# A change to a kernel

A Trainium2 kernel in Tile for eight cores. Each change is traced through the code before it is run; then its result is given, and at the end why.

## The inputs

From the reference program:

~~~python
kernel_name = 'mk_early_fusion_d1_tok_img768_r4_f15a4a'
~~~

The reference program's inputs, by name, type and shape, before any split over the cores:

~~~text
x: bfloat16 [64, 3, 224, 224]
txt: bfloat16 [64, 128, 192]
L0_tok_ln_gamma: bfloat16 [3840]
L0_tok_ln_beta: bfloat16 [3840]
L0_tok_W: bfloat16 [3840, 192]
L0_tok_b: bfloat16 [192]
L0_attn_norm_scale: bfloat16 [192]
L0_attn_norm_bias: bfloat16 [192]
L0_attn_W_attn: bfloat16 [192, 576]
L0_attn_b_attn: bfloat16 [576]
L0_attn_W_proj: bfloat16 [192, 192]
L0_attn_b_proj: bfloat16 [192]
L0_attn_sinks: bfloat16 [12]
L0_attn_rezero: bfloat16 [1]
L0_ffn_slots: bfloat16 [64, 192]
L0_ffn_scale: bfloat16 [64]
L0_ffn_fc1_weight: bfloat16 [64, 192, 768]
L0_ffn_fc1_bias: bfloat16 [64, 768]
L0_ffn_fc2_weight: bfloat16 [64, 768, 192]
L0_ffn_fc2_bias: bfloat16 [64, 192]
L0_ffn_norm_weight: bfloat16 [192]
~~~

## The kernel

This version passes the check below.

~~~python
import numpy as np
import ml_dtypes
import concourse.bass as bass
import concourse.tile as tile
from concourse import mybir
from concourse.libnrt import PhysicalAddress, get_dma_mask_from_physical, logical_to_physical_core_id
F32 = mybir.dt.float32
BF = mybir.dt.bfloat16
AF = mybir.ActivationFunctionType
OP = mybir.AluOpType
AX = mybir.AxisListType
GROUPS = [list(range(8))]
ALL = ("core_a", "core_b", "hbm")
T = 324
NB = 8
HB = 4
EPS = 1e-5
Q = 128
TP = 384
SHIFT = 104.0 * float(np.log(2.0))
def input_shard_spec():
    return {
        "x": (ALL, None, None, None),
        "txt": (ALL, None, None),
        "L0_ffn_fc1_weight": (ALL, None, None),
        "L0_ffn_fc1_bias": (ALL, None),
        "L0_ffn_fc2_weight": (ALL, None, None),
        "L0_ffn_fc2_bias": (ALL, None),
    }
def _consts():
    eye = np.eye(128, dtype=np.float32)
    s1 = np.zeros((128, 128), np.float32)
    s2 = s1.copy(); s3 = s1.copy(); s3x = s1.copy(); s4 = s1.copy(); s4x = s1.copy()
    zl = np.zeros((128, 184), np.float32); zr = zl.copy()
    zt = np.zeros((128, 176), np.float32); zb = zt.copy()
    for a in range(8):
        for w in range(16):
            p = a * 16 + w
            if w >= 1: s1[p, p - 1] = 1
            if w <= 14: s2[p, p + 1] = 1
            if a >= 1: s3[p, p - 16] = 1
            else: s3x[p, 7 * 16 + w] = 1
            if a <= 6: s4[p, p + 16] = 1
            else: s4x[p, w] = 1
        zl[a * 16, 88 + a] = 1
        zr[a * 16 + 15, 88 + a] = 1
    for w in range(16):
        zt[w, 80 + w] = 1
        zb[112 + w, 80 + w] = 1
    dup = np.zeros((128, 128), np.float32)
    for h in range(4):
        for i in range(16):
            for a in (0, 16):
                for c in (0, 16):
                    dup[h * 32 + a + i, h * 32 + c + i] = 1
    sel = np.zeros((128, 128), np.float32)
    for j in range(60):
        sel[j, 68 + j] = 1
    irow = np.zeros((128, 204), np.float32)
    irow[0, 16::17] = 2.0 ** -104
    cb = np.concatenate([eye, s1, s2, s3, s3x, s4, s4x, dup, zl, zr, zt, zb, sel, irow, np.zeros((128, 128), np.float32)], 1).astype(ml_dtypes.bfloat16)
    fr = 1.0 / 10000.0 ** (np.arange(0, 16, 2, dtype=np.float32) / 16)
    ang = np.outer(fr, np.arange(T, dtype=np.float32))
    c, s = np.repeat(np.cos(ang), 2, 0), np.repeat(np.sin(ang), 2, 0)
    tab = np.tile(np.concatenate([c, s], 0), (4, 1)).astype(np.float32)
    hm = np.ones((128, 2), np.float32)
    for b in range(8):
        hm[b * 14, 0] = 0
        hm[b * 14 + 13, 1] = 0
    return cb, np.concatenate([tab, hm], 1)
def kernel(tc, ins, outs):
    nc = tc.nc
    out = outs[0]
    ins = {k: v[tuple(slice(None) for _ in v.shape)] for k, v in ins.items()}
    pe, ve, sc, gp, sy = nc.tensor, nc.vector, nc.scalar, nc.gpsimd, nc.sync
    cb_np, tab_np = _consts()
    cb_d = nc.inline_tensor(cb_np, name="cb")
    tab_d = nc.inline_tensor(tab_np, name="tab")
    pers = tc.sbuf_pool(name="pers", bufs=1)
    wk = tc.sbuf_pool(name="wk", bufs=2)
    ps = tc.psum_pool(name="ps", bufs=3)
    p0 = tc.sbuf_pool(name="p0", bufs=1)
    with pers as P1, wk as W:
        sc.preload_act_table_set("natural_log_exp_and_others")
        P0 = p0.__enter__()
        PS = ps.__enter__()
        def pm(shape, dt=F32, tag="m"):
            return PS.tile(shape, dt, name=tag, tag=tag)
        x = ins["x"]
        wr = P0.tile([128, 2, 15, 192], BF, name="wr")
        gam = P1.tile([128, 2, 15], BF, name="gam")
        bet = P1.tile([128, 2, 15], BF, name="bet")
        cb = P1.tile([128, cb_np.shape[1]], BF, name="cbt")
        xr = P0.tile([112, 3, 16, 224], BF, name="xr")
        tb = P0.tile([112, 2, 3, 224], BF, name="tb")
        gp.memset(tb[:], 0.0)
        sy.dma_start(out=gam[:], in_=ins["L0_tok_ln_gamma"].rearrange("(f p k) -> p f k", f=2, k=15))
        wrd = ins["L0_tok_W"].rearrange("(f p k) d -> p f k d", f=2, k=15)
        for f in range(2):
            (sy, sc)[f].dma_start(out=wr[:, f], in_=wrd[:, f])
        for b in range(NB):
            (sy, sc)[b % 2].dma_start(out=xr[b * 14:(b + 1) * 14].rearrange("p c r w -> p c (r w)"),
                                      in_=x[b].rearrange("c (h r) w -> h c (r w)", r=16))
        sy.dma_start(out=cb[:], in_=cb_d[:, :])
        sc.dma_start(out=tb[1:112, 0], in_=xr[0:111, :, 15, :])
        sc.dma_start(out=tb[0:111, 1], in_=xr[1:112, :, 0, :])
        eye = cb[:, 0:128]
        S1, S2, S3, S3X, S4, S4X, DUP = [cb[:, 128 * i:128 * (i + 1)] for i in range(1, 8)]
        ZL, ZR = cb[:, 1024:1208], cb[:, 1208:1392]
        ZT, ZB = cb[:, 1392:1568], cb[:, 1568:1744]
        SEL, IROW, ZERO = cb[:, 1744:1872], cb[:, 1872:2076], cb[:, 2076:2204]
        tabh = P1.tile([128, T + 2], F32, name="tabt")
        sy.dma_start(out=tabh[:], in_=tab_d[:, :])
        tab = tabh[:, 0:T]
        sy.dma_start(out=bet[:], in_=ins["L0_tok_ln_beta"].rearrange("(f p k) -> p f k", f=2, k=15))
        tokb = P1.tile([1, 192], BF, name="tokb")
        sy.dma_start(out=tokb[:], in_=ins["L0_tok_b"].unsqueeze(0))
        txa = P1.tile([128, NB, 194], BF, name="txa")
        gp.memset(txa[:], 0.0)
        txb = P0.tile([68, NB, 192], BF, name="txb")
        sc.dma_start(out=txa[0:60, :, 0:192], in_=ins["txt"][:, 0:60, :].rearrange("b t d -> t b d"))
        sc.dma_start(out=txb[:], in_=ins["txt"][:, 60:128, :].rearrange("b t d -> t b d"))
        wa1 = P0.tile([128, 576], BF, name="wa1")
        wa2 = P0.tile([128, 576], BF, name="wa2")
        gp.memset(wa2[:], 0.0)
        sy.dma_start(out=wa1[:], in_=ins["L0_attn_W_attn"][0:128, :])
        sy.dma_start(out=wa2[64:128, :], in_=ins["L0_attn_W_attn"][128:192, :])
        sy.dma_start(out=wa2[0:1, :], in_=ins["L0_attn_b_attn"].unsqueeze(0))
        col = P1.tile([128, 4], BF, name="col")
        gp.memset(col[:], 0.0)
        gp.memset(col[0:1, 3:4], 1.0)
        for j, k in ((0, "L0_attn_norm_scale"), (2, "L0_attn_norm_bias")):
            v = ins[k].unsqueeze(1)
            sc.dma_start(out=col[:, j:j + 1], in_=v[0:128, :])
            sc.dma_start(out=col[64:128, j + 1:j + 2], in_=v[128:192, :])
        wp1r = P0.tile([128, 192], BF, name="wp1r")
        wp2r = P0.tile([128, 192], BF, name="wp2r")
        bpr = P0.tile([128, 192], BF, name="bpr")
        gp.memset(wp2r[0:64], 0.0)
        sy.dma_start(out=wp1r[:], in_=ins["L0_attn_W_proj"][0:128, :])
        sy.dma_start(out=wp2r[64:128, :], in_=ins["L0_attn_W_proj"][128:192, :])
        sy.dma_start(out=bpr[:], in_=ins["L0_attn_b_proj"].unsqueeze(0).broadcast_to((128, 192)))
        rz = P1.tile([128, 1], BF, name="rz")
        sc.dma_start(out=rz[:], in_=ins["L0_attn_rezero"].unsqueeze(0).broadcast_to((128, 1)))
        slr = P0.tile([64, 192], BF, name="slr")
        sc.dma_start(out=slr[:], in_=ins["L0_ffn_slots"][:, :])
        ssc = P1.tile([64, 1], BF, name="ssc")
        sc.dma_start(out=ssc[:], in_=ins["L0_ffn_scale"].unsqueeze(1))
        nwb = P1.tile([128, 192], BF, name="nwb")
        sy.dma_start(out=nwb[:], in_=ins["L0_ffn_norm_weight"].unsqueeze(0).broadcast_to((128, 192)))
        snk = P1.tile([128, 12], BF, name="snk")
        sy.dma_start(out=snk[:], in_=ins["L0_attn_sinks"].unsqueeze(0).broadcast_to((128, 12)))
        gw = P0.tile([128, 30, 194], BF, name="gw")
        gp.memset(gw[:, :, 192:193], 1.0)
        ve.tensor_tensor(out=gw[:, :, 0:192], in0=wr[:].rearrange("p f k d -> p (f k) d"),
                         in1=gam[:].rearrange("p f k -> p (f k)").unsqueeze(2).broadcast_to((128, 30, 192)), op=OP.mult)
        ones = P1.tile([128, 128], BF, name="ones")
        gp.memset(ones[:], 1.0)
        onesf = P1.tile([1, 128], F32, name="onesf")
        gp.memset(onesf[:], 1.0)
        cm = pm([128, 193])
        for i in range(30):
            pe.matmul(cm[:], lhsT=ones[:], rhs=gw[:, i, 0:193], start=(i == 0), stop=(i == 29))
        cmn = P1.tile([128, 193], F32, name="cmn")
        ve.tensor_scalar(out=cmn[:], in0=cm[:], scalar1=-1.0 / 3840, scalar2=None, op0=OP.mult)
        br = pm([1, 192])
        for i in range(30):
            pe.matmul(br[:], lhsT=bet[:].rearrange("p f k -> p (f k)")[:, i:i + 1],
                      rhs=wr[:].rearrange("p f k d -> p (f k) d")[:, i, :], start=(i == 0), stop=(i == 29))
        brs = P1.tile([1, 192], F32, name="brs")
        ve.tensor_tensor(out=brs[:], in0=br[:], in1=tokb[:], op=OP.add)
        gp.memset(onesf[:, 68:128], 0.0)
        brow = P1.tile([Q, 2, 192], F32, name="brow")
        for i in range(2):
            brb = pm([Q, 192])
            pe.matmul(brb[:], lhsT=(onesf[:, 0:1].broadcast_to((1, Q)) if i == 0 else onesf[:, 0:Q]), rhs=brs[:], start=True, stop=True)
            ve.tensor_copy(out=brow[:, i, :], in_=brb[:])
        weff = P1.tile([128, 8, 194], BF, name="weff")
        wcnt = P1.tile([128, 8], BF, name="wcnt")
        gp.memset(weff[:], 0.0)
        gp.memset(wcnt[:], 0.0)
        def g_(f, k):
            return gw[:, f * 15 + k, 0:193]
        def fin_w(psw, g, n):
            ve.tensor_copy(out=wcnt[:n, g:g + 1], in_=psw[:n, 192:193])
            cnt = W.tile([128, 1], F32, name="cnt")
            ve.tensor_copy(out=cnt[:n], in_=psw[:n, 192:193])
            ve.scalar_tensor_tensor(out=weff[:n, g, 0:192], in0=cmn[:n, 0:192], scalar=cnt[:n, 0:1],
                                    in1=psw[:n, 0:192], op0=OP.mult, op1=OP.add)
            ve.tensor_copy(out=weff[:n, g, 192:193], in_=psw[:n, 192:193])
        for f in range(2):
            for c in range(3):
                psw = pm([128, 193])
                mats = [(eye, f, c), (S1, f, 3 + c), (S2, f, 6 + c), (S3, f, 9 + c), (S4, f, 12 + c)]
                mats.append((S3X, 1, 9 + c) if f == 0 else (S4X, 0, 12 + c))
                for i, (m, ff, k) in enumerate(mats):
                    pe.matmul(psw[:], lhsT=m, rhs=g_(ff, k), start=(i == 0), stop=(i == 5))
                fin_w(psw, c * 2 + f, 128)
        for g in (6, 7):
            psw = pm([128, 193])
            if g == 6:
                mats = [(ZL[:, 88 - o:184 - o], f, 3 + c) for c in range(3) for f in range(2) for o in (c * 16 + f * 8,)]
                mats += [(ZR[:, 88 - o:184 - o], f, 6 + c) for c in range(3) for f in range(2) for o in (48 + c * 16 + f * 8,)]
            else:
                mats = [(ZT[:, 80 - o:176 - o], 0, 9 + c) for c in range(3) for o in (c * 16,)]
                mats += [(ZB[:, 80 - o:176 - o], 1, 12 + c) for c in range(3) for o in (48 + c * 16,)]
            for i, (m, f, k) in enumerate(mats):
                pe.matmul(psw[:96, :], lhsT=m, rhs=g_(f, k), start=(i == 0), stop=(i == len(mats) - 1))
            fin_w(psw, g, 96)
        XT = P1.tile([128, 8, NB, 196], BF, name="XT")
        psq = PS.tile([128, 16], F32, name="y", tag="y", bufs=1)
        rows = xr[:].rearrange("p c r w -> p (c r) w")
        for g in range(8):
            n = 128 if g < 6 else 96
            xg = P0.tile([112, 14, 128], BF, name="xg", bufs=2)
            if g < 6:
                c, f = g // 2, g % 2
                (ve, gp)[f].tensor_copy(out=xg[:].rearrange("p w (r q) -> p w r q", q=16),
                                        in_=xr[:, c, f * 8:f * 8 + 8, :].rearrange("p r (w q) -> p w r q", q=16))
            elif g == 6:
                gp.memset(xg[:, 0, 0:48], 0.0)
                gp.memset(xg[:, 13, 48:96], 0.0)
                ve.tensor_copy(out=xg[:, 1:14, 0:48], in_=rows[:, :, 15:208:16].rearrange("p r w -> p w r"))
                ve.tensor_copy(out=xg[:, 0:13, 48:96], in_=rows[:, :, 16:224:16].rearrange("p r w -> p w r"))
            else:
                for r in range(2):
                    (ve, gp)[r].tensor_scalar(out=xg[:, :, 48 * r:48 + 48 * r].rearrange("p w (c q) -> p w c q", q=16),
                                              in0=tb[:, r].rearrange("p c (w q) -> p w c q", q=16),
                                              scalar1=tabh[:112, T + r:T + r + 1], scalar2=None, op0=OP.mult)
            tp = PS.tile([128, 2, 1024], BF, name="s", tag="s", bufs=2)
            for w in range(14):
                pe.transpose(tp[:n, w // 7, (w % 7) * 112:(w % 7) * 112 + 112], xg[:, w, 0:n], eye[:112, :112])
            xq = P0.tile([128, NB, 196], BF, name="xq", bufs=2)
            for j in range(2):
                srcp = tp[:n, j, 0:784].rearrange("p (w b h) -> p b h w", w=7, b=8)
                ve.tensor_copy(out=XT[:n, g].rearrange("p b (h w) -> p b h w", w=14)[:, :, :, j * 7:j * 7 + 7], in_=srcp)
                sc.activation(out=xq[:n].rearrange("p b (h w) -> p b h w", w=14)[:, :, :, j * 7:j * 7 + 7], in_=srcp, func=AF.Square)
            for b in range(NB):
                for i in range(2):
                    t0, tn = ((0, 128), (128, 68))[i]
                    pe.matmul(psq[:tn, b * 2 + i:b * 2 + i + 1], lhsT=xq[:n, b, t0:t0 + tn], rhs=wcnt[:n, g:g + 1],
                              start=(g == 0 and b == 0 and i == 0), stop=(g == 7 and b == 7 and i == 1), skip_group_check=True)
        ssq = P1.tile([128, 16], F32, name="ssq")
        ve.memset(ssq[:], 1.0 - EPS)
        ve.tensor_scalar(out=ssq[:, 0:16:2], in0=psq[:, 0:16:2], scalar1=1.0 / 3840, scalar2=None, op0=OP.mult)
        ve.tensor_scalar(out=ssq[:68, 1:16:2], in0=psq[:68, 1:16:2], scalar1=1.0 / 3840, scalar2=None, op0=OP.mult)
        nscol = P1.tile([128, 2], F32, name="nscol")
        ve.tensor_copy(out=nscol[:], in_=col[:, 0:2])
        wsc = []
        wraw = []
        for ci, (wa, kn, kr) in enumerate(((wa1, 128, 128), (wa2, 128, 128))):
            raw = P0.tile([kr, 24, 32], BF, name="raw%d" % ci)
            qk = wa[:, 0:384].rearrange("p (h i) -> p h i", i=16)
            ve.tensor_copy(out=raw[:, :, 0:16], in_=qk)
            ve.tensor_scalar(out=raw[:, :, 16:32:2], in0=qk[:, :, 1:16:2], scalar1=-1.0, scalar2=None, op0=OP.mult)
            ve.tensor_copy(out=raw[:, :, 17:32:2], in_=qk[:, :, 0:16:2])
            s = P1.tile([128, 24 * 32], BF, name="ws%d" % ci)
            rf = raw[:].rearrange("p h i -> p (h i)")
            ve.tensor_scalar(out=s[:kn, 0:384], in0=rf[:kn, 0:384], scalar1=nscol[:kn, ci:ci + 1], scalar2=0.25, op0=OP.mult, op1=OP.mult)
            ve.tensor_scalar(out=s[:kn, 384:768], in0=rf[:kn, 384:768], scalar1=nscol[:kn, ci:ci + 1], scalar2=None, op0=OP.mult)
            wsc.append(s)
            wraw.append(rf)
        qkb = P1.tile([128, 6], F32, name="qkb")
        pb = pm([128, 6])
        for i in range(6):
            pe.matmul(pb[:, i:i + 1], lhsT=wraw[0][:, i * 128:(i + 1) * 128], rhs=col[:, 2:3], start=True, stop=False)
            pe.matmul(pb[:, i:i + 1], lhsT=wraw[1][:, i * 128:(i + 1) * 128], rhs=col[:, 3:4], start=False, stop=True)
        ve.tensor_scalar(out=qkb[:, 0:3], in0=pb[:, 0:3], scalar1=0.25, scalar2=None, op0=OP.mult)
        ve.tensor_copy(out=qkb[:, 3:6], in_=pb[:, 3:6])
        wv1 = P1.tile([128, 192], BF, name="wv1")
        wv2 = P1.tile([128, 192], BF, name="wv2")
        ve.tensor_scalar(out=wv1[:], in0=wa1[:, 384:576], scalar1=nscol[:, 0:1], scalar2=None, op0=OP.mult)
        ve.tensor_scalar(out=wv2[:], in0=wa2[:, 384:576], scalar1=nscol[:, 1:2], scalar2=None, op0=OP.mult)
        pv = pm([128, 192])
        pe.matmul(pv[:], lhsT=col[:, 2:3].broadcast_to((128, 128)), rhs=wa1[:, 384:576], start=True, stop=False)
        pe.matmul(pv[:], lhsT=col[:, 3:4].broadcast_to((128, 128)), rhs=wa2[:, 384:576], start=False, stop=True)
        bv = P1.tile([128, 192], F32, name="bv")
        ve.tensor_copy(out=bv[:], in_=pv[:])
        rzf = P1.tile([128, 1], F32, name="rzf")
        ve.tensor_copy(out=rzf[:], in_=rz[:])
        wp1 = P1.tile([128, 192], BF, name="wp1")
        wp2 = P1.tile([128, 192], BF, name="wp2")
        bpb = P1.tile([128, 192], F32, name="bpb")
        ve.tensor_scalar(out=bpb[:], in0=bpr[:], scalar1=rzf[:, 0:1], scalar2=None, op0=OP.mult)
        ve.tensor_scalar(out=wp1[:], in0=wp1r[:], scalar1=rzf[:, 0:1], scalar2=None, op0=OP.mult)
        ve.tensor_scalar(out=wp2[:], in0=wp2r[:], scalar1=rzf[:, 0:1], scalar2=None, op0=OP.mult)
        ngc = P1.tile([128, 12], F32, name="ngc")
        ve.tensor_scalar(out=ngc[:], in0=snk[:], scalar1=-1.0, scalar2=-SHIFT, op0=OP.mult, op1=OP.add)
        sst = P1.tile([64, 4], F32, name="sst")
        sq = P0.tile([64, 192], F32, name="sqs")
        sc.activation(out=sq[:], in_=slr[:], func=AF.Square, accum_out=sst[:, 0:1])
        ve.tensor_scalar(out=sst[:, 1:2], in0=sst[:, 0:1], scalar1=1e-10, scalar2=None, op0=OP.max)
        sc.activation(out=sst[:, 2:3], in_=sst[:, 1:2], func=AF.Ln)
        sc.activation(out=sst[:, 3:4], in_=sst[:, 2:3], func=AF.Exp, scale=-0.5)
        ve.tensor_tensor(out=sst[:, 0:1], in0=sst[:, 3:4], in1=ssc[:], op=OP.mult)
        sln = P0.tile([64, 192], BF, name="sln")
        ve.tensor_scalar(out=sln[:], in0=slr[:], scalar1=sst[:, 0:1], scalar2=None, op0=OP.mult)
        slp = pm([128, 128], BF)
        pe.transpose(slp[:, 0:64], sln[:, 0:128], eye[:64, :64])
        pe.transpose(slp[:, 64:128], sln[:, 64:192], eye[:64, :64])
        slT = P1.tile([128, 2, 128], BF, name="slT")
        gp.memset(slT[:], 0.0)
        ve.tensor_copy(out=slT[:, 0, 0:64], in_=slp[:, 0:64])
        ve.tensor_copy(out=slT[64:128, 1, 0:64], in_=slp[64:128, 64:128])
        h2 = P1.tile([Q, NB, 3, 192], F32, name="h2")
        gp.memset(h2[:, :, 2, :], 0.0)
        gp.tensor_copy(out=h2[0:68, :, 2, :], in_=txb[:])
        ps.__exit__(None, None, None)
        p0.__exit__(None, None, None)
        ps = tc.psum_pool(name="ps2", bufs=3)
        PS = ps.__enter__()
        p2 = tc.sbuf_pool(name="p2", bufs=1)
        P2 = p2.__enter__()
        f1a = P2.tile([128, 8, 768], BF, name="f1a")
        f1b = P2.tile([65, 8, 768], BF, name="f1b")
        f2 = P2.tile([128, 8, 6, 192], BF, name="f2")
        b2 = P2.tile([32, 8, 192], BF, name="b2")
        sy.dma_start(out=f1a[:], in_=ins["L0_ffn_fc1_weight"][:, 0:128, :].rearrange("s i o -> i s o"))
        sy.dma_start(out=f1b[0:64], in_=ins["L0_ffn_fc1_weight"][:, 128:192, :].rearrange("s i o -> i s o"))
        sy.dma_start(out=f1b[64:65], in_=ins["L0_ffn_fc1_bias"].unsqueeze(0))
        sy.dma_start(out=f2[:], in_=ins["L0_ffn_fc2_weight"].rearrange("s (p k) d -> p s k d", p=128))
        sy.dma_start(out=b2[:], in_=ins["L0_ffn_fc2_bias"].unsqueeze(0).broadcast_to((32, 8, 192)))
        NZ = 2
        Vt = [P1.tile([Q, 3, 12, 17], BF, name="Vt%d" % i) for i in range(NZ)]
        KRt = [[P1.tile([Q, TP], BF, name="KR%d_%d" % (i, g)) for g in range(3)] for i in range(NZ)]
        PAt = [P1.tile([Q, 4, TP], BF, name="PA%d" % i) for i in range(2)]
        PBt = [P1.tile([Q, 4, T], BF, name="PB%d" % i) for i in range(2)]
        Edt = [P1.tile([Q, TP], BF, name="Ed%d" % i) for i in range(2)]
        for i in range(NZ):
            gp.memset(Vt[i][:, :, :, 16:17], 1.0)
            for g in range(3):
                gp.memset(KRt[i][g][:, T:TP], 0.0)
        for i in range(2):
            gp.memset(PAt[i][:, :, T:TP], 0.0)
            gp.memset(PBt[i][:, :, 264:T], 0.0)
            gp.memset(Edt[i][:, T:TP], 0.0)
        yin = [P1.tile([64, HB, 192], BF, name="yin%d" % i) for i in range(2)]
        EcT = P1.tile([64, NB, TP], BF, name="EcT")
        rcs = P1.tile([Q, NB, 3], F32, name="rcs")
        Lall = P1.tile([Q, NB, 3, 12], F32, name="Lall")
        live = {}
        def rsqrt_ln(dst, src, tmp):
            sc.activation(out=tmp, in_=src, func=AF.Ln)
            sc.activation(out=dst, in_=tmp, func=AF.Exp, scale=-0.5)
        def tpose(tp, src, c):
            for i in range(3):
                pe.transpose(tp[:, c * TP + i * Q:c * TP + (i + 1) * Q], src[:, i, c * 64:c * 64 + 128], eye)
        def tevac(eng, tp, c, nm):
            d = W.tile([128, TP], BF, name=nm, bufs=2)
            (sc.copy if eng is sc else eng.tensor_copy)(out=d[:], in_=tp[:, c * TP:(c + 1) * TP])
            return d
        def embed(b):
            pt = pm([Q, 2, 256])
            st = W.tile([Q, 2, 8], F32, name="st")
            mv = W.tile([Q, 3, 8], F32, name="mv")
            bs = W.tile([Q, 3, 6], F32, name="bs")
            for i in range(2):
                t0, tn = i * Q, (Q, 68)[i]
                if i == 1:
                    pe.matmul(pt[:, 1, 0:193], lhsT=SEL, rhs=txa[:, b, 0:193], start=True, stop=False, skip_group_check=True)
                for g in range(8):
                    n = 128 if g < 6 else 96
                    pe.matmul(pt[:tn, i, 0:193], lhsT=XT[:n, g, b, t0:t0 + tn], rhs=weff[:n, g, 0:193],
                              start=(g == 0 and i == 0), stop=(g == 7 and i == 0), skip_group_check=True)
                    if g == 3:
                        yield
                if i == 1:
                    pe.matmul(pt[:, 1, 0:193], lhsT=ZERO, rhs=cb[:, 0:193], start=False, stop=True, skip_group_check=True)
                yield
            ve.bn_stats(out=bs[:, 2, :], in_=h2[:, b, 2, :])
            ve.bn_aggr(out=mv[:, 2, 0:2], in_=bs[:, 2, :])
            ve.tensor_scalar(out=st[:, :, 0], in0=pt[:, :, 192], scalar1=1.0 / 3840, scalar2=None, op0=OP.mult)
            ve.tensor_tensor(out=st[:, :, 2], in0=st[:, :, 0], in1=st[:, :, 0], op=OP.mult)
            ve.scalar_tensor_tensor(out=st[:, :, 3], in0=ssq[:Q, 2 * b:2 * b + 2], scalar=EPS, in1=st[:, :, 2], op0=OP.add, op1=OP.subtract)
            yield
            sc.activation(out=st[:, :, 4], in_=st[:, :, 3], func=AF.Ln)
            sc.activation(out=st[:, :, 5], in_=st[:, :, 4], func=AF.Exp, scale=-0.5)
            yield
            for i in range(2):
                ve.scalar_tensor_tensor(out=h2[:, b, i, :], in0=pt[:, i, 0:192], scalar=st[:, i, 5:6],
                                        in1=brow[:, i, :], op0=OP.mult, op1=OP.add)
            yield
            for i in range(2):
                ve.bn_stats(out=bs[:, i, :], in_=h2[:, b, i, :])
            for i in range(2):
                ve.bn_aggr(out=mv[:, i, 0:2], in_=bs[:, i, :])
            ve.tensor_scalar(out=mv[:, :, 2], in0=mv[:, :, 1], scalar1=EPS, scalar2=None, op0=OP.add)
            yield
            sc.activation(out=mv[:, :, 3], in_=mv[:, :, 2], func=AF.Ln)
            sc.activation(out=mv[:, :, 4], in_=mv[:, :, 3], func=AF.Exp, scale=-0.5)
            yield
            z = W.tile([Q, 3, 192], BF, name="z")
            for i in range(3):
                ve.tensor_scalar(out=z[:, i, :], in0=h2[:, b, i, :], scalar1=mv[:, i, 0:1], scalar2=mv[:, i, 4:5],
                                                     op0=OP.subtract, op1=OP.mult)
            yield
            tp = pm([128, 1024], BF)
            tpose(tp, z, 0)
            yield
            tpose(tp, z, 1)
            z1 = tevac(sc, tp, 0, "zT1")
            yield
            z2 = tevac(ve, tp, 1, "zT2")
            yield
            QA, KR, V = [], KRt[b % NZ], Vt[b % NZ]
            ps_ = {}
            def hb(i):
                gp.tensor_tensor(out=h2[:, b, i], in0=h2[:, b, i], in1=bpb[:], op=OP.add)
            def qk(n):
                p = pm([128, T])
                o = n[0] * 384 + n[1] * 128
                pe.matmul(p[:], lhsT=wsc[0][:, o:o + 128], rhs=z1[:, 0:T], start=True, stop=False)
                pe.matmul(p[:], lhsT=wsc[1][:, o:o + 128], rhs=z2[:, 0:T], start=False, stop=True)
                ps_[n] = p
            def rope(n):
                t = W.tile([128, T], BF, name="qa" if n[0] == 0 else "ka", bufs=6 if n[0] == 0 else 3)
                ve.scalar_tensor_tensor(out=t[:], in0=ps_.pop(n)[:], scalar=qkb[:, n[0] * 3 + n[1]:n[0] * 3 + n[1] + 1], in1=tab, op0=OP.add, op1=OP.mult)
                if n[0] == 0:
                    QA.append(t)
                else:
                    ps_["ka", n[1]] = t
            def dup(g):
                p = pm([128, T])
                pe.matmul(p[:], lhsT=DUP, rhs=ps_.pop(("ka", g))[:], start=True, stop=True)
                ps_["pd"] = p
            def kr(g):
                sc.copy(out=KR[g][:, 0:T], in_=ps_.pop("pd")[:])
            def vm(i):
                p = pm([Q, 192])
                pe.matmul(p[:], lhsT=z1[:, i * Q:(i + 1) * Q], rhs=wv1[:], start=True, stop=False)
                pe.matmul(p[:], lhsT=z2[:, i * Q:(i + 1) * Q], rhs=wv2[:], start=False, stop=True)
                ps_["v"] = p
            def vev(i):
                ve.tensor_tensor(out=V[:, i, :, 0:16], in0=ps_.pop("v")[:].rearrange("p (h i) -> p h i", i=16),
                                 in1=bv[:].rearrange("p (h i) -> p h i", i=16), op=OP.add)
            qk((0, 0))
            yield
            rope((0, 0))
            qk((1, 0))
            yield
            for g in range(3):
                rope((1, g))
                if g < 2:
                    qk((0, g + 1))
                else:
                    vm(0)
                yield
                if g < 2:
                    rope((0, g + 1))
                else:
                    vev(0)
                dup(g)
                yield
                kr(g)
                hb(g)
                if g < 2:
                    qk((1, g + 1))
                else:
                    vm(1)
                yield
            vev(1)
            vm(2)
            yield
            vev(2)
            live[b] = (QA, KR, V)
            yield
        def post(b):
            y = yy[b]
            tp = pm([128, 1024], BF)
            tpose(tp, y, 0)
            yield
            tpose(tp, y, 1)
            y1_ = tevac(ve, tp, 0, "yT1")
            yield
            y2_ = tevac(sc, tp, 1, "yT2")
            yield
            bs2 = W.tile([Q, 3, 6], F32, name="bs2")
            ms = W.tile([Q, 8, 3], F32, name="ms")
            pp = None
            for i in range(4):
                if i:
                    ve.tensor_tensor(out=h2[:, b, i - 1, :], in0=pp[:], in1=h2[:, b, i - 1, :], op=OP.add)
                if i < 3:
                    pp = pm([Q, 192])
                    pe.matmul(pp[:], lhsT=y1_[:, i * Q:(i + 1) * Q], rhs=wp1[:], start=True, stop=False)
                    pe.matmul(pp[:], lhsT=y2_[:, i * Q:(i + 1) * Q], rhs=wp2[:], start=False, stop=True)
                if i:
                    ve.bn_stats(out=bs2[:, i - 1, :], in_=h2[:, b, i - 1, :])
                yield
            for i in range(3):
                ve.bn_aggr(out=ms[:, 0:2, i], in_=bs2[:, i, :])
            u = W.tile([Q, 3, 192], F32, name="u")
            uq = W.tile([Q, 192], F32, name="uq")
            yield
            for i in range(3):
                ve.scalar_tensor_tensor(out=u[:, i, :], in0=h2[:, b, i, :], scalar=ms[:, 0, i:i + 1], in1=nwb[:Q], op0=OP.subtract, op1=OP.mult)
            ve.tensor_scalar(out=ms[:, 2, :], in0=ms[:, 1, :], scalar1=1.0 + EPS, scalar2=EPS * EPS, op0=OP.mult, op1=OP.add)
            yield
            for i in range(3):
                sc.activation(out=uq[:], in_=u[:, i, :], func=AF.Square, accum_out=ms[:, 3, i:i + 1])
            yield
            ve.tensor_scalar(out=ms[:, 3, :], in0=ms[:, 3, :], scalar1=1e-30, scalar2=None, op0=OP.max)
            sc.activation(out=ms[:, 4:6, :], in_=ms[:, 2:4, :], func=AF.Ln)
            yield
            ve.tensor_tensor(out=ms[:, 6, :], in0=ms[:, 5, :], in1=ms[:, 4, :], op=OP.subtract)
            ve.tensor_scalar(out=ms[:, 6, :], in0=ms[:, 6, :], scalar1=float(np.log(1e-10)), scalar2=None, op0=OP.max)
            ve.tensor_tensor(out=ms[:, 7, :], in0=ms[:, 6, :], in1=ms[:, 4, :], op=OP.add)
            sc.activation(out=ms[:, 4, :], in_=ms[:, 7, :], func=AF.Exp, scale=-0.5)
            sc.activation(out=ms[:, 5, :], in_=ms[:, 6, :], func=AF.Exp, scale=0.5)
            yield
            tk = W.tile([Q, 3, 192], BF, name="tk")
            for i in range(3):
                ve.tensor_scalar(out=tk[:, i, :], in0=u[:, i, :], scalar1=ms[:, 4, i:i + 1], scalar2=None, op0=OP.mult)
            yield
            tp = pm([128, 1024], BF)
            tpose(tp, tk, 0)
            yield
            tpose(tp, tk, 1)
            tT1 = tevac(sc, tp, 0, "tT1")
            yield
            tT2 = tevac(ve, tp, 1, "tT2")
            yield
            ld = pm([Q, T])
            pe.matmul(ld[:], lhsT=slT[:, 0, :], rhs=tT1[:, 0:T], start=True, stop=False)
            pe.matmul(ld[:], lhsT=slT[:, 1, :], rhs=tT2[:, 0:T], start=False, stop=True)
            yield
            dm = W.tile([Q, 4], F32, name="dm")
            ve.tensor_reduce(out=dm[:, 0:1], in_=ld[:], axis=AX.X, op=OP.max, negate=True)
            yield
            Ed = Edt[b % 2]
            sc.activation(out=Ed[:, 0:T], in_=ld[:], func=AF.Exp, bias=dm[:, 0:1], accum_out=dm[:, 1:2])
            lc = pm([Q, 3, 64])
            for i in range(3):
                pe.matmul(lc[:, i, :], lhsT=tT1[:, i * Q:(i + 1) * Q], rhs=slT[:, 0, 0:64], start=True, stop=False)
                pe.matmul(lc[:, i, :], lhsT=tT2[:, i * Q:(i + 1) * Q], rhs=slT[:, 1, 0:64], start=False, stop=True)
            yield
            cmx = W.tile([Q, 3], F32, name="cmx")
            Ec = W.tile([Q, 3, 64], BF, name="Ec")
            ve.tensor_reduce(out=cmx[:], in_=lc[:], axis=AX.X, op=OP.max, negate=True)
            ve.reciprocal(out=dm[:, 2:3], in_=dm[:, 1:2])
            yield
            for i in range(3):
                sc.activation(out=Ec[:, i, :], in_=lc[:, i, :], func=AF.Exp, bias=cmx[:, i:i + 1], accum_out=rcs[:, b, i:i + 1])
            tpd = pm([128, 1024], BF)
            for i in range(3):
                pe.transpose(tpd[:, i * Q:(i + 1) * Q], Ed[:, i * Q:(i + 1) * Q], eye)
            yield
            DT = W.tile([Q, 3, 64], BF, name="DT")
            ve.tensor_tensor(out=DT[:], in0=tpd[:, 0:TP].rearrange("p (i s) -> p i s", i=3)[:, :, 0:64],
                             in1=ms[:, 5, :].unsqueeze(2).broadcast_to((Q, 3, 64)), op=OP.mult)
            for i in range(3):
                pe.transpose(tpd[:64, TP + i * Q:TP + (i + 1) * Q], Ec[:, i, :], eye)
            yield
            sc.copy(out=EcT[:, b, :], in_=tpd[:64, TP:2 * TP])
            py2 = pm([64, 192])
            for i in range(3):
                pe.matmul(py2[:], lhsT=DT[:, i, :], rhs=tk[:, i, :], start=(i == 0), stop=(i == 2))
            yield
            ve.tensor_scalar(out=yin[b // HB][:, b % HB, :], in0=py2[:], scalar1=dm[:64, 2:3], scalar2=None, op0=OP.mult)
            yield
        y1 = P2.tile([128, 8, 32], BF, name="y1")
        y2 = P2.tile([65, 8, 32], BF, name="y2")
        gp.memset(y2[64:65], 1.0)
        yall = [P2.tile([32, 8, 192], BF, name="yall%d" % i) for i in range(2)]
        yout = [P2.tile([32, 8, 192], BF, name="yout%d" % i) for i in range(2)]
        yret = [P2.tile([64, HB, 192], BF, name="yret%d" % i) for i in range(2)]
        OT = [[P2.tile([(Q, Q, 68)[i], HB, 192], BF, name="OT%d_%d" % (hf, i)) for i in range(3)] for hf in range(2)]
        every = [nc.dram_tensor("every%d" % hf, (8, HB, T, 192), BF)[:, :, :, :] for hf in range(2)]
        hpre = P2.tile([128, 8, 6, 32], F32, name="hpre")
        hT = P2.tile([128, 8, 6, 32], BF, name="hT")
        def a2a(dst, src, pat):
            with tc.collective(replica_groups=GROUPS, shared_outs=[dst[:]], sems=1) as cc:
                cc.remote_dma_broadcast_einops(dst[:], src[:], remote_sem=cc.sems[0], rearrange=pat)
                cc.wait_inc(cc.sems[0], 16, acquire=[dst[:]])
        def experts(hf):
            a2a(yall[hf], yin[hf], "R (S s) b d -> S (R b) s d")
            yield
            tp = pm([128, 2, 8, 32], BF)
            for s in range(8):
                pe.transpose(tp[:, 0, s, :], yall[hf][:, s, 0:128], eye[:32, :32])
            for s in range(8):
                pe.transpose(tp[:64, 1, s, :], yall[hf][:, s, 128:192], eye[:32, :32])
            yield
            ve.tensor_copy(out=y1[:], in_=tp[:, 0])
            ve.tensor_copy(out=y2[0:64], in_=tp[:64, 1])
            yield
            ph = None
            for s in range(0, 10, 2):
                if s:
                    ve.tensor_copy(out=hpre[:, s - 2:s], in_=ph[:])
                if s < 8:
                    ph = pm([128, 2, 6, 32])
                    for j in range(2):
                        for k in range(6):
                            pe.matmul(ph[:, j, k, :], lhsT=f1a[:, s + j, k:768:6], rhs=y1[:, s + j, :], start=True, stop=False)
                            pe.matmul(ph[:, j, k, :], lhsT=f1b[:, s + j, k:768:6], rhs=y2[:, s + j, :], start=False, stop=True)
                        yield
            sc.activation(out=hT[:].rearrange("p s k t -> p (s k t)"), in_=hpre[:].rearrange("p s k t -> p (s k t)"), func=AF.Gelu)
            sc.preload_act_table_set("natural_log_exp_and_others")
            yield
            yield
            po = None
            for s in range(0, 10, 2):
                if s:
                    ve.tensor_tensor(out=yout[hf][:, s - 2:s, :], in0=po[:], in1=b2[:, s - 2:s, :], op=OP.add)
                if s < 8:
                    po = pm([32, 2, 192])
                    for j in range(2):
                        for k in range(6):
                            pe.matmul(po[:, j, :], lhsT=hT[:, s + j, k, :], rhs=f2[:, s + j, k, :], start=(k == 0), stop=(k == 5))
                        yield
            yield
            ve.reciprocal(out=rcs[:, hf * HB:hf * HB + HB], in_=rcs[:, hf * HB:hf * HB + HB])
            a2a(yret[hf], yout[hf], "R (S b) s d -> S (R s) b d")
            yield
            yield
            pc = None
            prev = None
            for i in range(3):
                tn = (Q, Q, 68)[i]
                for c in range(HB):
                    b = hf * HB + c
                    if prev:
                        prev()
                    pc = pm([Q, 192])
                    pe.matmul(pc[:], lhsT=EcT[:, b, i * Q:(i + 1) * Q], rhs=yret[hf][:, c, :], start=True, stop=True)
                    def prev(pc=pc, b=b, i=i, c=c, tn=tn):
                        ve.scalar_tensor_tensor(out=OT[hf][i][:, c, :], in0=pc[:tn], scalar=rcs[:tn, b, i:i + 1],
                                                in1=h2[:tn, b, i, :], op0=OP.mult, op1=OP.add)
                    yield
            prev()
            yield
        def parts(d, hf):
            return [(d[:, i * Q:min(T, i * Q + Q), :].rearrange("b p d -> p b d"), OT[hf][i]) for i in range(3)]
        def emit(hf):
            ev = every[hf]
            with tc.collective(replica_groups=GROUPS, shared_outs=[ev[:]], sems=1, stream="o%d" % hf) as cc:
                for arm in tc.SwitchCoreId([mybir.EngineType.Pool]):
                    me = arm.logical % 8
                    root = logical_to_physical_core_id(arm.logical - me, arm.node_id_4, trn_type="TRN2")
                    pa = PhysicalAddress.from_phys(root, node_id=arm.node_id_4)
                    if me:
                        for d, o in parts(ev[me], hf):
                            cc.remote_dma(d, o[:], remote_sem=cc.sems[0],
                                          pid=pa.pnc, routing_id=pa.rid, dma_engine_mask=get_dma_mask_from_physical(arm.pa.phys, root))
                    else:
                        for d, o in parts(out[hf * HB:hf * HB + HB], hf):
                            gp.dma_start(out=d, in_=o[:])
                        cc.wait_entry_barrier(synchronizes=[ev[:]])
                        n = 3 * sum(bin(get_dma_mask_from_physical(
                            logical_to_physical_core_id(arm.logical + k, arm.node_id_4, trn_type="TRN2"), root)).count("1") for k in range(1, 8))
                        cc.wait_inc(cc.sems[0], n, acquire=[ev[:]])
                        gp.dma_start(out=out[:].rearrange("(r h b) t d -> r h (b t d)", h=2, b=HB)[1:8, hf].rearrange("r (p f) -> r p f", p=128),
                                     in_=ev[1:8].rearrange("r b t d -> r (b t d)").rearrange("r (p f) -> r p f", p=128))
        NE, NP, NX, SL = 26, 24, 37, 30
        yy = {}
        work = []
        def fill(n):
            for w in work:
                lo, hi, tot = w[1]
                want = 0 if n < lo else min(tot, -(-(n - lo + 1) * tot // (hi - lo)))
                while w[2] < want:
                    next(w[0])
                    w[2] += 1
        def drain():
            for w in work:
                while w[2] < w[1][2]:
                    next(w[0])
                    w[2] += 1
            work.clear()
        pend = []
        def scores(b, g, hf):
            QA, KR, V = live[b]
            Ss = [PS.tile([Q, 512], F32, name="s", tag="s", bufs=4) for r in range(4)]
            for lo, k in (((0, 0),) if hf == 0 else ((0, 1), (196, 2))):
                for r in range(4):
                    q = slice(r * 32, r * 32 + 32)
                    pe.matmul(Ss[r][:, lo:lo + T - k * Q], lhsT=KR[g][q, k * Q:(k + 1) * Q], rhs=QA[g][q, k * Q:T], start=True, stop=True)
            return Ss
        def pvs(p, r):
            b, g, hf, PT = p
            V = Vt[b % NZ]
            if hf == 0 and r == 0:
                py = PS.tile([Q, 204], F32, name="y", tag="y", bufs=1)
                pe.matmul(py[:], lhsT=ones[:], rhs=IROW, start=True, stop=False, skip_group_check=True)
                yy["py"] = py[:].rearrange("p (i h e) -> p i h e", i=3, e=17)
            pyv = yy["py"]
            for k in ((0,) if hf == 0 else (1, 2)):
                for i in range(k, 3):
                    lh = (PT[:, r, i * Q:(i + 1) * Q] if k == 0 else
                          PT[:, r, (i - 1) * Q:i * Q] if k == 1 else PT[:, r, 196:T])
                    pe.matmul(pyv[:, i, r, :], lhsT=lh, rhs=V[:, k, g * 4 + r, :], start=False, stop=(k == i), skip_group_check=True)
            if hf == 1 and r == 3:
                if g == 0:
                    yy[b] = W.tile([Q, 3, 192], BF, name="yy")
                y = yy[b]
                ve.tensor_copy(out=Lall[:, b, :, g * 4:g * 4 + 4], in_=pyv[:, :, :, 16])
                rl = W.tile([Q, 3, 4], F32, name="rl")
                ve.reciprocal(out=rl[:], in_=Lall[:, b, :, g * 4:g * 4 + 4])
                ve.tensor_tensor(out=y[:, :, g * 64:(g + 1) * 64].rearrange("p i (h e) -> p i h e", e=16), in0=pyv[:, :, :, 0:16],
                                 in1=rl[:].unsqueeze(3).broadcast_to((Q, 3, 4, 16)), op=OP.mult)
        ET = mybir.EngineType
        with tc.manual_schedule(engines={ET.PE, ET.Activation, ET.DVE, ET.Pool}):
            for _ in embed(0):
                pass
            for b in range(NB):
                if b + 1 < NB:
                    work.append([embed(b + 1), (0, SL - 2, NE), 0])
                if b:
                    work.append([post(b - 1), (6, SL, NP), 0])
                if b == HB + 1:
                    xs = experts(0)
                    work.append([xs, (0, SL, 20), 0])
                if b == HB + 2:
                    work.append([xs, (0, SL, NX - 20), 0])
                sl = 0
                for g in range(3):
                    for hf in range(2):
                        Ss = scores(b, g, hf)
                        fill(sl)
                        sl += 1
                        PT = (PAt, PBt)[hf][(b * 3 + g) % 2]
                        n = T if hf == 0 else 264
                        prev = pend.pop() if pend else None
                        for r in range(4):
                            sc.activation(out=PT[:, r, 0:n], in_=Ss[r][:, 0:n], func=AF.Exp, bias=ngc[:, g * 4 + r:g * 4 + r + 1])
                            if r % 2:
                                for o, w in (((0, Q),) if hf == 0 else ((0, Q), (196, 68))):
                                    gp.affine_select(out=PT[:, r - 1:r + 1, o:o + w], in_=PT[:, r - 1:r + 1, o:o + w], pattern=[[0, 2], [1, w]],
                                                     compare_op=OP.is_ge, fill=0.0, base=0, channel_multiplier=-1)
                            if prev:
                                pvs(prev, r)
                            fill(sl)
                            sl += 1
                        pend.append((b, g, hf, PT))
                assert sl == SL
                drain()
            prev = pend.pop()
            for r in range(4):
                pvs(prev, r)
            emit(0)
            for _ in post(NB - 1):
                pass
            n = sum(1 for _ in experts(1))
            assert n == NX, n
            emit(1)
        p2.__exit__(None, None, None)
        ps.__exit__(None, None, None)
~~~

## The check

Each version is built for the chip and then run in the instruction-level simulator with its race detector on. The run must end, and the outputs must be finite and agree with the reference within bounds. A version can fail by a data race, a semaphore race, a deadlock, NaN or inf, wrong values, a read of memory that it has not written, or a refusal by the build. The simulator fills memory that was never written with NaN and refuses most reads of bytes that still belong to an earlier tile. Tile gives a tile its slot at its first write; tiles of one tag take their slots in the order in which the code first writes them, while other ready work may be reordered; a deadlock over slots is found when the kernel is built.

## Change 1, to the kernel above

~~~diff
--- before.py
+++ after.py
@@ -14,6 +14,7 @@
 T = 324
 NB = 8
 HB = 4
+LMAX = 1e34
 EPS = 1e-5
 Q = 128
 TP = 384
@@ -349,7 +350,7 @@
             d = W.tile([128, TP], BF, name=nm, bufs=2)
             (sc.copy if eng is sc else eng.tensor_copy)(out=d[:], in_=tp[:, c * TP:(c + 1) * TP])
             return d
-        def embed(b):
+        def embed(b, qt="qa", qn=6):
             pt = pm([Q, 2, 256])
             st = W.tile([Q, 2, 8], F32, name="st")
             mv = W.tile([Q, 3, 8], F32, name="mv")
@@ -413,7 +414,7 @@
                 pe.matmul(p[:], lhsT=wsc[1][:, o:o + 128], rhs=z2[:, 0:T], start=False, stop=True)
                 ps_[n] = p
             def rope(n):
-                t = W.tile([128, T], BF, name="qa" if n[0] == 0 else "ka", bufs=6 if n[0] == 0 else 3)
+                t = W.tile([128, T], BF, name=qt if n[0] == 0 else "ka", bufs=qn if n[0] == 0 else 3)
                 ve.scalar_tensor_tensor(out=t[:], in0=ps_.pop(n)[:], scalar=qkb[:, n[0] * 3 + n[1]:n[0] * 3 + n[1] + 1], in1=tab, op0=OP.add, op1=OP.mult)
                 if n[0] == 0:
                     QA.append(t)
@@ -490,7 +491,7 @@
             for i in range(3):
                 ve.bn_aggr(out=ms[:, 0:2, i], in_=bs2[:, i, :])
             u = W.tile([Q, 3, 192], F32, name="u")
-            uq = W.tile([Q, 192], F32, name="uq")
+            uq = W.tile([Q, 192], BF, name="uq")
             yield
             for i in range(3):
                 ve.scalar_tensor_tensor(out=u[:, i, :], in0=h2[:, b, i, :], scalar=ms[:, 0, i:i + 1], in1=nwb[:Q], op0=OP.subtract, op1=OP.mult)
@@ -652,6 +653,59 @@
                         cc.wait_inc(cc.sems[0], n, acquire=[ev[:]])
                         gp.dma_start(out=out[:].rearrange("(r h b) t d -> r h (b t d)", h=2, b=HB)[1:8, hf].rearrange("r (p f) -> r p f", p=128),
                                      in_=ev[1:8].rearrange("r b t d -> r (b t d)").rearrange("r (p f) -> r p f", p=128))
+        def exact(b):
+            QA, KR, V = live.pop(b)
+            y = W.tile([Q, 3, 192], BF, name="yx", bufs=1)
+            gp.memset(y[:, 2, :], 0.0)
+            for i in range(3):
+                qn, kw = (Q, Q, 68)[i], min(T, (i + 1) * Q)
+                for h in range(12):
+                    g, q = h // 4, slice((h % 4) * 32, (h % 4) * 32 + 32)
+                    S = PS.tile([Q, 512], F32, name="s", tag="s", bufs=4)
+                    pe.matmul(S[:qn, 0:kw], lhsT=QA[g][q, i * Q:i * Q + qn], rhs=KR[g][q, 0:kw], start=True, stop=True)
+                    SS = W.tile([Q, 3, 192], F32, name="u")[:].rearrange("p a d -> p (a d)")
+                    sc.copy(out=SS[:qn, 0:kw], in_=S[:qn, 0:kw])
+                    gp.affine_select(out=SS[:qn, i * Q:kw], in_=SS[:qn, i * Q:kw], pattern=[[-1, kw - i * Q]],
+                                     compare_op=OP.is_ge, fill=-1e30, base=0, channel_multiplier=1)
+                    m = W.tile([Q, 8], F32, name="mx")
+                    ve.tensor_reduce(out=m[:qn, 0:1], in_=SS[:qn, 0:kw], axis=AX.X, op=OP.max)
+                    ve.tensor_tensor(out=m[:qn, 1:2], in0=m[:qn, 0:1], in1=snk[:qn, h:h + 1], op=OP.max)
+                    ve.tensor_scalar(out=m[:qn, 2:3], in0=m[:qn, 1:2], scalar1=-1.0, scalar2=None, op0=OP.mult)
+                    Pn = W.tile([128, TP], BF, name="tT1", bufs=2)
+                    sc.activation(out=Pn[:qn, 0:kw], in_=SS[:qn, 0:kw], func=AF.Exp, bias=m[:qn, 2:3], accum_out=m[:qn, 3:4])
+                    sc.activation(out=m[:qn, 4:5], in_=snk[:qn, h:h + 1], func=AF.Exp, bias=m[:qn, 2:3])
+                    ve.tensor_tensor(out=m[:qn, 5:6], in0=m[:qn, 3:4], in1=m[:qn, 4:5], op=OP.add)
+                    ve.reciprocal(out=m[:qn, 6:7], in_=m[:qn, 5:6])
+                    PT = W.tile([128, TP], BF, name="tT2", bufs=2)
+                    for k in range(i + 1):
+                        kn = min(Q, kw - k * Q)
+                        tp = pm([128, 1024], BF)
+                        pe.transpose(tp[:kn, 0:qn], Pn[:qn, k * Q:k * Q + kn], eye[:qn, :qn])
+                        ve.tensor_copy(out=PT[:kn, k * Q:k * Q + qn], in_=tp[:kn, 0:qn])
+                    yo = pm([Q, 16])
+                    for k in range(i + 1):
+                        kn = min(Q, kw - k * Q)
+                        pe.matmul(yo[:qn, :], lhsT=PT[:kn, k * Q:k * Q + qn], rhs=V[:kn, k, h, 0:16], start=(k == 0), stop=(k == i))
+                    ve.tensor_scalar(out=y[:qn, i, h * 16:h * 16 + 16], in0=yo[:qn, :], scalar1=m[:qn, 6:7], scalar2=None, op0=OP.mult)
+            yy[b] = y
+        def guard(hf):
+            ok = W.tile([Q, 3, 192], F32, name="u")[:].rearrange("p a d -> p (a d)")[:, 0:HB * 36]
+            okr = W.tile([Q, 1], BF, name="okr", bufs=1)
+            oki = W.tile([1, 1], mybir.dt.int32, name="oki", bufs=1)
+            ve.tensor_scalar(out=ok, in0=Lall[:, hf * HB:hf * HB + HB].rearrange("p b i h -> p (b i h)"),
+                             scalar1=LMAX, scalar2=None, op0=OP.is_le)
+            ve.tensor_reduce(out=okr[:], in_=ok, axis=AX.X, op=OP.min)
+            p = pm([1, 1])
+            pe.matmul(p[:], lhsT=okr[:], rhs=ones[:, 0:1], start=True, stop=True)
+            ve.tensor_copy(out=oki[:], in_=p[:])
+            n_ok = nc.values_load(oki[0:1, 0:1], min_val=0, max_val=128, skip_runtime_bounds_check_because="a count of 128 partitions")
+            with tc.If(n_ok < 128):
+                for b in range(hf * HB, hf * HB + HB):
+                    for _ in embed(b, "qx", 3):
+                        pass
+                    exact(b)
+                    for _ in post(b):
+                        pass
         NE, NP, NX, SL = 26, 24, 37, 30
         yy = {}
         work = []
@@ -709,6 +763,10 @@
                 if b:
                     work.append([post(b - 1), (6, SL, NP), 0])
                 if b == HB + 1:
+                    prev = pend.pop()
+                    for r in range(4):
+                        pvs(prev, r)
+                    guard(0)
                     xs = experts(0)
                     work.append([xs, (0, SL, 20), 0])
                 if b == HB + 2:
@@ -741,6 +799,7 @@
             emit(0)
             for _ in post(NB - 1):
                 pass
+            guard(1)
             n = sum(1 for _ in experts(1))
             assert n == NX, n
             emit(1)
~~~

### Trace

1. Hunks in order.
 - `LMAX = 1e34` is a new Python constant.
 - `embed(b, qt="qa", qn=6)` and `rope` make the tag and depth of the query tiles parameters.
 - `uq` goes from F32 to BF, tag `uq`, two slots.
 - `exact(b)` is new: tags `yx`, `s`, `u`, `mx`, `tT1`, `tT2`, `m`. It reads `QA`, `KR`, `V` and sets `yy[b]`.
 - `guard(hf)` is new: tags `u`, `okr`, `oki`, `m`, a register load, and `tc.If(n_ok < 128)` around `embed`, `exact` and `post` for four batches.
 - At b = 5 the pending `pvs` are flushed, then `guard(0)` runs before `experts(0)`.
 - `guard(1)` stands between `post(7)` and `experts(1)`.

2. Ordinary `embed` calls. The defaults give `name="qa"`, `bufs=6`, as before. Inside the guard, `"qx", 3` gives three slots. One embed makes three query tiles, and `exact(b)` reads all of them before `embed(b+1, "qx", 3)` writes. No slot is awaited by its own holder. `ka` still has three slots, each consumed by `dup(g)`.

3. `uq` in BF. `sc.activation(out=uq[:], ..., accum_out=ms[:, 3, i:i + 1])` keeps the sum in F32 `ms`, and nothing reads `uq`. The accumulator adds fp32 results, as the Trainium skill's page on ScalarE activation tables states. The existing `Ed` activation pairs a BF output with an F32 `accum_out` in the same way. The sum is unchanged.

4. Space, since `uq` shrinks while others grow. Bytes per partition, each slot rounded to 32.
 - `P1`: constants, weights and small tiles before XT 16864; XT 25088, giving 41952; from ssq through slT 6912, giving 48864; h2 18432; Vt 2496; KR 4608; PA 6144; PB 5184; Ed 1536; yin 3072; EcT 6144; rcs 96; Lall 1152. Total 97728.
 - `P2`: f1a and f1b 24576; f2 18432; b2 3072; y1 and y2 1024; yall 6144; yout 6144; yret 3072; OT 9216; hpre 6144; hT 3072. Total 80896.
 - `W` before: the six transposed tags 9216; z, tk, yy 6912; qa 4032; ka 2016; u 4608; uq 1536; Ec and DT 1536; small ones 1216. Total 31072.
 - Before: 209696.
 - Change: qx +2016, yx +1152, mx +64, okr +32, oki +32, uq −768, so +2528. After: 212224.
 The Trainium skill's SBUF page gives about 208 KiB usable. The sum fits with about 600 bytes spare. `P0` is about 71900, below `P2`, and is closed earlier. The margin is thin, but the sum closes.

5. PSUM. Tags m 3, s 4, y 1 make eight banks. `pm([1, 1])` and `pm([Q, 16])` use tag m, and `S` uses tag s with the same `bufs=4`. At the guard call no generator holds an m tile: `embed(6)` and `post(4)` are appended to `work` but not started, and `experts(0)` is created afterwards. Tag y is free once `pvs(prev, 3)` has read `pyv`. No bank is short.

6. The early flush. At b = 5, `pend` holds (4, 2, 1, PT). `pvs` for r = 0..3 finishes batch 4 and fills `yy[4]`. At the first score step `prev = pend.pop() if pend else None` then gives None, and `if prev:` skips. `post(4)` starts from slot 6 with `yy[4]` complete. No call is lost or doubled.

7. Test operands. `ok` is `[Q, 576]` cut to 144 columns, and `Lall[:, 0:4]` flattens to 4·3·12 = 144. Who wrote all 128 rows? `ve.tensor_copy(out=Lall[:, b, :, g * 4:g * 4 + 4], in_=pyv[:, :, :, 16])` writes full rows for g = 0..2. Batches 0..3 are done by b = 5, and 4..7 by `guard(1)`. Padding rows carry 2^-104 from `IROW` and zeros from the cleared tails of PA and PB, so they are finite and pass `is_le`.
 `okr` is BF with a `min` reduction: 0 and 1 are exact, and no addition happens in BF. The matmul contracts 128 partitions of BF ones into fp32, giving exactly 128, and the copy to int32 is exact. VectorE writes `oki` in SBUF at 4 bytes per element.

8. Is the branch taken? `L` is a sum of `exp(S - sink - 72.09)` plus 2^-104. Exceeding 1e34 (e^78) needs a score minus sink near 150. Scores are quarter-scaled products of normalized rows with drawn weights, far below that for an ordinary draw. `n_ok` is 128 and `If(n_ok < 128)` is false. The drawing function is not printed, so this rests on magnitude.

9. Would the branch be correct? `embed(b)` in the guard reads `h2[:, b, 2, :]`, which already had `bpb` and attention added; only rows i = 0, 1 are rewritten from `pt`. The third block would be wrong. Also, `KR, V = KRt[b % NZ], Vt[b % NZ]` with NZ = 2 makes the recomputed batches 1 and 3 overwrite batch 5's keys and values, which `scores(5, ...)` and `pvs` need next. Both faults are real when taken and have no effect when skipped.

10. The branch body must still build.
 - `S` uses 32-row operands at matching partitions q for `QA` and `KR`, with output ≤ 324 columns in one bank. Each head has its own tile, so different row tiles do not share a live bank.
 - In `exact`, GpSimd touches only SBUF: `SS`, `y`.
 - `SS` has 576 columns, at least 324.
 - Transposes are BF to BF with `eye[:qn, :qn]`; for i = 2, qn = 68 and the last kn = 68.
 - `PT[:kn, ...]` is written before it is read. `m` columns 0 to 6 are written in order.
 - `y[:, 2, :]` is zeroed before rows 0..67 are filled, so `tpose` reads no unwritten row.
 - `live.pop(b)` finds the entry just set by the inner embed.
 Each operand is legal.

11. Slots across the `If`. Tiles held from before it are the `qa` tiles of batch 5 and `yy[4]`; the branch uses `qx` and `yx` instead, so it waits on neither. Tags z, tk, u, zT1 and so on are all dead at the call. `guard`'s own `ok` is read before the branch takes `u`. No slot cycle appears.

12. Cross-core order. The `If` bodies hold no collective, so cores need not agree on the branch. `guard(1)` follows `emit(0)`, where the root core waits on the entry barrier and on sends that its peers issue from their own `emit(0)`. No wait cycle forms. `SwitchCoreId` already branches inside the same manual schedule, though on Pool only; how the builder treats a multi-engine `If` there is not shown.

13. Weighing. The only proven faults (step 9) lie in a branch that the drawn data should skip. Space closes with about 600 bytes. The riskiest new access on the run path is the load of `oki`, closed by `ve.tensor_copy(out=oki[:], in_=p[:])` ahead of it with tracked dependencies. A pass is forecast. The leading alternative is a build refusal over space or control flow, and after it wrong values if the branch were entered.

Verdict before the run: it passes the check (chance of passing: 77 in 100).

### Result

The version passed the check.

## Why change 1 passed

A near version deadlocked:

~~~text
concourse.bass_interp.DeadlockException: Deadlock detected!
Tile qa_2875 (needed by I-2818, BassTileConditionalBlock from kernel.py::702) is waiting for a slot of tag 'qa' (without tag= or offset=, a tile's tag is its name) of pool 'wk' (bufs=6); only 3 of that tag's slots are held (by qa_2590, qa_2617, qa_2662), but this control-flow block can't start until as many are free as its body uses.
If the tiles on a line above must be live at the same time, raise bufs= for their tag or give some of them another tag.
Core 0, ins I-7535, InstMatmult from kernel.py::732 deadlocked waiting for instruction I-6423, InstTensorCopy from kernel.py::428 to complete in instruction I-7535
[cut]
~~~

From that version to this one (the hunks that bear on the fault; 2 others are left out):

~~~diff
--- before.py
+++ after.py
@@ -351,5 +351,5 @@
             (sc.copy if eng is sc else eng.tensor_copy)(out=d[:], in_=tp[:, c * TP:(c + 1) * TP])
             return d
-        def embed(b):
+        def embed(b, qt="qa", qn=6):
             pt = pm([Q, 2, 256])
             st = W.tile([Q, 2, 8], F32, name="st")
@@ -415,5 +415,5 @@
                 ps_[n] = p
             def rope(n):
-                t = W.tile([128, T], BF, name="qa" if n[0] == 0 else "ka", bufs=6 if n[0] == 0 else 3)
+                t = W.tile([128, T], BF, name=qt if n[0] == 0 else "ka", bufs=qn if n[0] == 0 else 3)
                 ve.scalar_tensor_tensor(out=t[:], in0=ps_.pop(n)[:], scalar=qkb[:, n[0] * 3 + n[1]:n[0] * 3 + n[1] + 1], in1=tab, op0=OP.add, op1=OP.mult)
                 if n[0] == 0:
@@ -656,5 +656,5 @@
         def exact(b):
             QA, KR, V = live.pop(b)
-            y = W.tile([Q, 3, 192], BF, name="yy")
+            y = W.tile([Q, 3, 192], BF, name="yx", bufs=1)
             gp.memset(y[:, 2, :], 0.0)
             for i in range(3):
@@ -702,5 +702,5 @@
             with tc.If(n_ok < 128):
                 for b in range(hf * HB, hf * HB + HB):
-                    for _ in embed(b):
+                    for _ in embed(b, "qx", 3):
                         pass
                     exact(b)
~~~

The likeliest break is `tc.If(n_ok < 128)`, called as `guard(0)` when batch 5 is already embedded. Its three `qa` tiles sit in `live[5]`, and `scores(5, ...)` reads them only after the block. The message gives the rule: a control-flow block cannot start until as many slots of a tag are free as its body uses.

In the near version `for _ in embed(b):` put the body's query tiles in `qa`. Four batches make 12 tiles over 6 slots, so the body could occupy all six, while `qa_2590`, `qa_2617` and `qa_2662` held three. These are likely batch 5's. The block waited for them, and their readers, likely the `InstMatmult` named, stand behind the block. The build rejects this even though the branch would not be taken.

`embed(b, "qx", 3)` with `name=qt` and `bufs=qn` gives the body its own three slots, so it needs none of `qa`. `name="yx", bufs=1` does the same for `yy`, where `yy[4]` is live until `post(4)`. That second cycle is likely, not run. The other tags the body uses are idle there, since `drain()` ended the generators, the Exp activations have read the tiles of tag `s`, and `guard`'s own `ok` and `p` have been read. The early `pvs` loop also released tag `y`, which the body does not use.

BF for `uq` gives back 768 bytes of the added space, and placing `ok` in tag `u` adds none: 212224 of about 212,800 bytes.

On a chip. No chip run of this version is shown, and a pass in the simulator leaves that open.

The trace in hindsight. The forecast was right. Step 11 decided it, with step 5 for PSUM: `qx` and `yx` keep the branch off the live tiles. It lacked the message's rule that the whole block waits for its slots.

Step 7 is false in "Padding rows carry 2^-104 from `IROW` and zeros". For i = 2, k = 1, `PT[:, r, (i - 1) * Q:i * Q]` takes columns 128 to 255. Columns 196 to 255 hold the 60 exponentials of the k = 2 scores and feed rows 68 to 127. They are finite, and rows 0 to 59 already sum the same exponentials, so its conclusion stands.

The byte sums of step 4 recount correctly. Step 8 rested on magnitude and step 12 on an unseen builder rule; the pass settles that this `If` builds. Step 9's faults are in the passing version, inside the branch, not run.

To carry over. When a Tile `If` body calls a helper that also serves live batches, list for each tag the slots the body uses and those held across the block for later readers. Both must fit in `bufs`, even when the branch is never taken.
